# A change to a kernel

A Trainium2 kernel in raw Bass. Each change is traced through the code before it is run; then its result is given, and at the end why.

## The inputs

From the reference program:

~~~python
kernel_name = 'mk_flamingo_gated_d2_seqx_r2_77bf70'
~~~

The reference program's inputs, by name, type and shape:

~~~text
x: float32 [16, 512, 512]
ctx_1024: float32 [16, 120, 512]
g_xattn: float32 [2]
g_ffn: float32 [2]
L0_xattn_Wq: float32 [512, 512]
L0_xattn_bq: float32 [512]
L0_xattn_Wkv: float32 [512, 1024]
L0_xattn_bkv: float32 [1024]
L0_xattn_Wo: float32 [512, 512]
L0_xattn_bo: float32 [512]
L0_ffn_Wg: float32 [512, 512]
L0_ffn_bg: float32 [512]
L0_ffn_We: float32 [8, 512, 512]
L0_ffn_be: float32 [8, 512]
L1_xattn_Wq: float32 [512, 512]
L1_xattn_bq: float32 [512]
L1_ffn_weight: float32 [512, 512]
L1_ffn_bias: float32 [512]
~~~

## The kernel

This version passes the check below. Parts that the changes do not touch are left out, as marked.

~~~python
from contextlib import ExitStack
import concourse.bass as bass
from concourse import mybir
F32 = mybir.dt.float32
F32R = mybir.dt.float32r
BF16 = mybir.dt.bfloat16
U32 = mybir.dt.uint32
I32 = mybir.dt.int32
ALU = mybir.AluOpType
ACT = mybir.ActivationFunctionType
AX_X = mybir.AxisListType.X
P = 128
BATCHES, SEQ, D = 16, 512, 512
KEYS = 120
TILES = SEQ // P
CHUNKS = D // P
HEADS = 16
HEAD = D // HEADS
GROUP = P // HEAD
# ... lines 20 to 26 stand in the diff
        self.nc, self.ctx, self.phase, self.sems = nc, ctx, phase, []
    def sbuf(self, name, shape, dtype=F32):
        return self.ctx.enter_context(self.nc.sbuf_tensor(self.phase + name, shape, dtype))
    def psum(self, name, shape, dtype=F32):
        return self.ctx.enter_context(self.nc.psum_tensor(self.phase + name, shape, dtype))
    def sem(self, name):
        self.sems.append(self.nc.alloc_semaphore(name=self.phase + name))
        return self.sems[-1]
    def clear_semaphores(self):
        self.nc.clear_and_free_semaphores(self.sems)
        self.nc.all_engine_barrier()
def wait(eng, sem, n):
    if not isinstance(n, int) or n > 0:
        eng.wait_ge(sem, n)
def wait_apart(eng, sem, n, passed):
    wait(eng, sem, n)
    if not isinstance(n, int):
        eng.sem_inc(passed, 1)
def three_pass(pe, out, left, right, first=True, last=True, k=P):
# ... lines 46 to 49 left out
def prepare(nc, hold, t, consts):
    with ExitStack() as ctx:
        mem = Memory(nc, ctx, "prepare_")
        raw = [mem.sbuf(f"raw_weight{i}", [P, CHUNKS, D]) for i in range(3)]
# ... lines 54 to 75 left out
        raw_loaded = [mem.sem(f"raw_loaded{i}") for i in range(3)]
        rows_loaded = mem.sem("rows_loaded")
        weight_hi, weight_lo = mem.sem("weight_hi"), mem.sem("weight_lo")
# ... lines 79 to 215 left out
        def _(dve):
# ... lines 217 to 251 left out
            batch(BATCHES - 1, True)
def constants(nc, mem, t):
# ... lines 254 to 261 stand in the diff
    count_own = mem.sbuf("count_own", [P, EXPERTS], I32)
    with nc.Block() as block:
        @block.gpsimd
        def _(pool):
            pool.memset(c["ident"][:], 0.0).then_inc(filled, 1)
            pool.memset(c["ident_half"][:], 0.0).then_inc(filled, 1)
# ... lines 268 to 273 stand in the diff
            for out, source, keep, fill in ((c["ident"], c["ident"], ALU.not_equal, 1.0),
                                            (c["ident_half"], c["ident_half"], ALU.not_equal, 1.0),
                                            (c["before"], c["ones"], ALU.is_gt, 0.0)):
                pool.affine_select(out=out[:], in_=source[:], compare_op=keep, fill=fill, base=0,
                                   pattern=[[1, P]], channel_multiplier=-1).then_inc(c["ready"], 1)
        @block.sync
        def _(sp):
            sp.dma_start(c["gates"][:, 0:2], t["g_xattn"].partition_broadcast(P)).then_inc(gates_loaded, 16)
            sp.dma_start(c["gates"][:, 2:4], t["g_ffn"].partition_broadcast(P)).then_inc(gates_loaded, 16)
        @block.scalar
# ... lines 284 to 290 stand in the diff
        return nc.dram_tensor(name, shape, dtype).ap()
    return {"k0_pairs": table("k0_pairs", [BATCHES, P, 2, CHUNKS, KEYS]),
            "fold_pairs": table("fold_pairs", [BATCHES, P, 2, CHUNKS, KEYS]),
            "v0_rows": table("v0_rows", [BATCHES, KEYS, D]),
# ... lines 295 to 301 stand in the diff
    def __getitem__(self, name):
        k = self.index[name]
        return self.start + k, k % 2
def attend_and_route(nc, hold, t, consts, keep):
    with ExitStack() as ctx:
        mem = Memory(nc, ctx, "attend_")
# ... lines 308 to 310 left out
        stats, moments = mem.sbuf("stats", [P, TILES, 6]), mem.sbuf("moments", [P, TILES, 2])
        spread, istd, offset = [mem.sbuf(n, [P, TILES]) for n in ("spread", "istd", "offset")]
        half = mem.sbuf("half", [P, TILES])
        xn = mem.sbuf("xn", [P, TILES, D])
# ... lines 315 to 323 left out
        x1 = mem.sbuf("x1", [P, TILES, ROW])
# ... lines 325 to 336 left out
        place = mem.sbuf("place", [P, TILES], U32)
        score = mem.psum("score", [P, GROUP, SEQ])
        sums = mem.psum("sums", [P, 2, D])
        turns = mem.psum("turns", [P, 2, CHUNKS, P])
        S = {n: mem.sem(n) for n in (
            "rows_loaded", "row_scaled", "x_loaded", "k_loaded", "v_loaded", "filled", "stats_made",
            "moments_made", "spread_made", "istd_made", "mean_turned", "offset_made", "xn_ready",
            "x_biased", "sum_ready", "sum_done", "turn_ready", "turn_done", "x_hi", "q_hi", "q_stacked0",
# ... lines 345 to 352 stand in the diff
            names = [("query", 2), ("gate", 0), ("query", 3), ("gate", 1), ("gate", 2), ("gate", 3),
                     ("query", 0), ("ranks", 0), ("counts", 0), ("query", 1)] + [("back", i) for i in range(TILES)]
# ... lines 355 to 383 left out
        passed = consts["passed"]
# ... lines 385 to 388 left out
            def load_x(b, odd, start=0):
                wait(sp, S["sum_done"], start)
                sp.dma_start(x[:, odd], t["x"][b].rearrange("(t p) d -> p t d", p=P)).then_inc(S["x_loaded"], 16)
# ... lines 392 to 418 left out
            def iteration(b, odd, s, r, route, attend, prefetch):
                if prefetch:
                    load_x(b + 1, 1 - odd, s.start)
                if attend:
                    stack(b, 2, s)
                    stack(b, 3, s)
                if prefetch:
                    stack(b + 1, 0, s)
                    load_keys(b + 1)
                    stack(b + 1, 1, s)
                    load_values(b + 1)
# ... lines 430 to 622 left out
        def _(dve):
# ... lines 624 to 662 left out
            def tile_stats(b, odd, i):
                if i == 0:
                    dve.wait_ge(S["x_loaded"], 16 * (b + 1))
                    wait(dve, S["xn_ready"], TILES * b)
                dve.bn_stats(stats[:, i, :], x[:, odd, i, :]).then_inc(S["stats_made"], 1)
# ... lines 668 to 691 left out
                dve.tensor_copy(expert[:], expert_u[:]).then_inc(S["expert_made"], 1)
# ... lines 693 to 696 left out
            def place_rows(uses, b):
# ... lines 698 to 706 left out
                dve.tensor_tensor(keep["counts"][:], keep["counts"][:], sums[:, bank, 0:EXPERTS], ALU.add
                                  ).then_inc(S["sum_done"], 1)
                dve.tensor_tensor(rank_own[:], rank[:], one_hot[:], ALU.mult).then_inc(S["rank_picked"], 1)
                dve.wait_ge(S["rank_picked"], b + 1)
                dve.tensor_reduce(rank_sum[:], rank_own[:], AX_X, ALU.add).then_inc(S["rank_summed"], 1)
                dve.wait_ge(S["rank_summed"], b + 1)
# ... lines 713 to 723 stand in the diff
# ... lines 724 to 729 left out
                dve.scalar_tensor_tensor(x1[:, i, 0:D], sums[:, bank, :], consts["gates"][:, 0:1], x[:, odd, i, :],
                                         ALU.mult, ALU.add).then_inc(S["sum_done"], 1)
# ... lines 732 to 740 left out
            dve.tensor_scalar(bo_row[:], bo_row[:], consts["gates"][:, 0:1], None, ALU.mult).then_inc(S["row_scaled"], 1)
# ... lines 742 to 748 left out
            def iteration(b, odd, s, r, route, attend, prefetch):
# ... lines 750 to 810 left out
                if attend:
# ... lines 812 to 818 stand in the diff
            pool.wait_ge(S["filled"], 1)
            def normalize(b, odd):
                wait_apart(pool, S["moments_made"], TILES * (b + 1), passed)
                pool.tensor_scalar(spread[:], moments[:, :, 1], EPS, None, ALU.add).then_inc(S["spread_made"], 1)
                pool.tensor_scalar(offset[:], moments[:, :, 0], -1.0, None, ALU.mult).then_inc(S["mean_turned"], 1)
                pool.wait_ge(S["spread_made"], b + 1)
                pool.tensor_tensor(istd[:], spread[:], half[:], ALU.pow).then_inc(S["istd_made"], 1)
                pool.wait_ge(S["mean_turned"], b + 1)
                pool.wait_ge(S["istd_made"], b + 1)
                pool.tensor_tensor(offset[:], offset[:], istd[:], ALU.mult).then_inc(S["offset_made"], 1)
# ... lines 829 to 839 left out
            def normalize_routed(b, i):
# ... lines 841 to 850 left out
                wait_apart(pool, S["offset1_made"], n, passed)
                pool.tensor_scalar(xn1[:, i, :], x1[:, i, 0:D], x1[:, i, D:D + 1], x1[:, i, D + 1:D + 2],
                                   ALU.mult, ALU.add).then_inc(S["xn1_ready"], 1)
# ... lines 854 to 859 stand in the diff
            normalize(0, 0)
            add_bias(0, 0)
            def iteration(b, odd, s, r, route, attend, prefetch):
                if prefetch:
                    normalize(b + 1, 1 - odd)
                    add_bias(b + 1, 1 - odd)
                if route:
                    scatter(b - 1)
                if attend:
                    for i in range(TILES):
# ... lines 870 to 890 stand in the diff
        x = [mem.sbuf(f"x{i}", [P, ROW]) for i in range(BUFFERS)]
# ... lines 892 to 897 stand in the diff
        raw_loaded = [mem.sem(f"raw_loaded{i}") for i in range(2)]
        rows_loaded, weight_hi, weight_lo = mem.sem("rows_loaded"), mem.sem("weight_hi"), mem.sem("weight_lo")
        loaded = [mem.sem(f"loaded{i}") for i in range(BUFFERS)]
        stored = [mem.sem(f"stored{i}") for i in range(BUFFERS)]
# ... lines 902 to 909 stand in the diff
        def tiles_in_turn(eng, tile):
            rounds = SLOTS // BUFFERS
            for k in range(BUFFERS):
                tile(0, k, BUFFERS)
            with eng.Fori(1, rounds - 1) as i:
                for k in range(BUFFERS):
                    tile(i, k, BUFFERS)
            for k in range(BUFFERS):
                tile(rounds - 1, k, BUFFERS - 1 - k)
        def expert_weights(e):
            return t["L0_ffn_We"][e].rearrange("(c p) n -> p c n", p=P)
# ... lines 921 to 940 stand in the diff
                at = sp.value_load(row_of[0:1, bass.ds(n, 1)], min_val=0, max_val=EXPERTS * (REGION + P) - P)
                return t["routed"][bass.ds(at, P), :]
# ... lines 943 to 964 stand in the diff
# ... lines 965 to 968 left out
            counts = keep["counts"]
# ... lines 970 to 980 left out
            step(dve.tensor_reduce(expert[:], past[:], AX_X, ALU.add), 8)
            step(dve.tensor_tensor(past_rows[:], past[:], wide(stride[:]), ALU.mult), 9)
# ... lines 983 to 1007 stand in the diff
                if left:
                    turn_lo(n + 1, k + 1)
                e = dve.value_load(expert_of[0:1, bass.ds(n, 1)], min_val=0, max_val=EXPERTS - 1)
                dve.wait_ge(summed, n + 1)
# ... lines 1012 to 1021 stand in the diff
                act.wait_ge(raw_loaded[e % 2], 16 * (e // 2 + 1))
                act.activation(w[0][:, e], raw[e % 2][:], ACT.Copy).then_inc(weight_hi, 1)
            def normalize(loads, n, k):
                act.wait_ge(loaded[k], 16 * loads)
                act.activation(xn[k % 2][:], x[k][:, 0:D], ACT.Identity, bias=x[k][:, D + 1:D + 2],
                               scale=x[k][:, D:D + 1]).then_inc(normalized, 1)
# ... lines 1028 to 1033 left out
            def tile(i, k, left):
                n = i * BUFFERS + k
                if left:
                    turn_hi(n + 1, k + 1)
                if left > 1:
                    normalize(i + 1 + (k + 2) // BUFFERS, n + 2, (k + 2) % BUFFERS)
                act.wait_ge(biased, n + 1)
                wait(act, mixed, n - 1)
                act.activation(after[k % 2][:], before[k % 2][:], ACT.Relu).then_inc(clipped, 1)
            tiles_in_turn(act, tile)
        @block.tensor
        def _(pe):
            def turn(n, k):
# ... lines 1047 to 1053 left out
            def tile(i, k, left):
                n = i * BUFFERS + k
                if left:
                    turn(n + 1, k + 1)
                e = pe.value_load(expert_of[0:1, bass.ds(n, 1)], min_val=0, max_val=EXPERTS - 1)
                pe.wait_ge(turned_lo, n + 1)
                wait(pe, biased, n - 1)
                for c in range(CHUNKS):
                    last = three_pass(pe, sums[:, k % 2, :], [h[:, c, :] for h in x_t[k % 2]],
                                      [h[:, bass.ds(e, 1), c, :].squeeze(1) for h in w], c == 0, c == CHUNKS - 1)
                last.then_inc(summed, 1)
# ... lines 1065 to 1067 left out
def quantize_weights(nc, t, consts, keep):
    with ExitStack() as ctx:
        mem = Memory(nc, ctx, "quantize_")
# ... lines 1071 to 1075 left out
        loaded, magnitudes_summed, totalled, thresholds_made, compared, made, turned, kept = [mem.sem(n) for n in (
            "loaded", "magnitudes_summed", "totalled", "thresholds_made", "compared", "made", "turned", "kept")]
        ctx.callback(mem.clear_semaphores)
        with nc.Block() as block:
# ... lines 1080 to 1109 left out
            def _(act):
                for c in range(CHUNKS):
                    act.wait_ge(turned, c + 1)
                    act.activation(keep["ternary_t"][:, c, :], turns[:, c, 0:D], ACT.Copy).then_inc(kept, 1)
                act.wait_ge(kept, CHUNKS)
# ... lines 1115 to 1126 stand in the diff
        x_t = [mem.sbuf(f"x_t_{h}", [P, CHUNKS, SEQ], F32R) for h in ("hi", "lo")]
# ... lines 1128 to 1136 left out
        x3n = [mem.sbuf(f"x3n{i}", [P, D]) for i in range(2)]
        largest = mem.sbuf("largest", [P, TILES])
        score_bank, score_turns, prob_turns = mem.psum("score_bank", [P, SEQ]), mem.psum("score_turns", [P, TILES, P]), \
# ... lines 1140 to 1166 stand in the diff
            def load_keys(b):
# ... lines 1168 to 1176 stand in the diff
                    wait_apart(sp, S["scores_ready"], j + 1, passed)
                    load_bias(j + 1)
                if score:
                    wait_apart(sp, S["attended"], TILES * j, passed)
                    sp.dma_start(values[0:KEYS].bitcast(F32), t["v1_pairs"][j]).then_inc(S["values_loaded"], 16)
# ... lines 1182 to 1196 stand in the diff
                pool.tensor_scalar(spread[:], moments[:, :, 1], EPS, None, ALU.add).then_inc(spread_made, 1)
                pool.tensor_scalar(offset[:], moments[:, :, 0], -1.0, None, ALU.mult).then_inc(mean_turned, 1)
                pool.wait_ge(spread_made, b + 1)
                pool.tensor_tensor(istd[:], spread[:], half[:], ALU.pow).then_inc(istd_made, 1)
# ... lines 1201 to 1231 stand in the diff
            def turn_x(b):
                for i in range(TILES):
                    n = TILES * b + i
                    pe.wait_ge(S["xn_ready"], n + 1)
                    if not (isinstance(n, int) and n < 2):
                        pe.wait_ge(S["turned_lo"], n - 1)
                    for c in range(CHUNKS):
# ... lines 1239 to 1245 stand in the diff
                    wait(pe, S["scores_ready"], j)
# ... lines 1247 to 1275 left out
        def _(act):
            def turn_hi(b):
# ... lines 1278 to 1286 stand in the diff
                    act.wait_ge(S["scored"], j + 1)
                    act.activation(scores[0:KEYS, :], score_bank[0:KEYS, :], ACT.Identity, bias=key_bias[0:KEYS, :],
                                   scale=D ** -0.5).then_inc(S["scores_ready"], 1)
                if turn:
                    turn_hi(j + 1)
                if score:
                    act.wait_ge(S["peak_turned"], j + 1)
                    wait(act, S["probs_turned"], j)
                    wait(act, S["inverted"], j)
# ... lines 1296 to 1308 stand in the diff
                    act.wait_ge(S["probs_turned"], j + 1)
                    wait(act, S["attended"], TILES * j)
                    act.activation(probs_t[0][0:KEYS, :], prob_turns[0:KEYS].rearrange("p i n -> p (i n)"), ACT.Copy
                                   ).then_inc(S["probs_hi"], 1)
# ... lines 1313 to 1327 stand in the diff
                    hi, lo = [h[:, :, i * P:(i + 1) * P] for h in x_t]
# ... lines 1329 to 1338 stand in the diff
                    dve.wait_ge(S["scores_turned"], j + 1)
# ... lines 1340 to 1345 stand in the diff
                    for i in range(TILES):
# ... lines 1347 to 1359 stand in the diff
                        dve.wait_ge(S["x3n_ready"], START + TILES * (j - 2) + i + 1)
                        dve.tensor_reduce(largest[:, i:i + 1], x3n[i % 2][:], AX_X, ALU.max, apply_absolute_value=True
                                          ).then_inc(S["largest_made"], 1)
                    wait_apart(dve, S["offset3_made"], j - 1, passed)
# ... lines 1364 to 1376 left out
                if score:
                    dve.wait_ge(S["weighed"], TILES * (j + 1))
                    wait(dve, S["mixed"], TILES * j)
                    dve.reciprocal(share[:], total[:]).then_inc(S["inverted"], 1)
                    dve.wait_ge(S["inverted"], j + 1)
                    dve.tensor_scalar(gain[:], share[:], consts["gates"][:, 1:2], None, ALU.mult).then_inc(S["gain_made"], 1)
# ... lines 1383 to 1390 stand in the diff
    with ExitStack() as ctx:
        mem = Memory(nc, ctx, "quantized_")
        COUNT = BATCHES * TILES
# ... lines 1394 to 1396 left out
        scale, offset = mem.sbuf("scale", [P, COUNT]), mem.sbuf("offset", [P, COUNT])
# ... lines 1398 to 1402 left out
        S = {n: mem.sem(n) for n in ("row_loaded", "row_scaled", "step", "reduced", "scaled", "rounded", "turned", "turned_kept",
                                     "summed", "biased", "mixed", "stored")}
        passed = consts["passed"]
        def tiles_in_turn(eng, tile):
            for k in range(ROUND):
                tile(k, k, ROUND)
            with eng.Fori(1, COUNT // ROUND - 1) as i:
                for k in range(ROUND):
                    tile(i * ROUND + k, k, ROUND)
# ... lines 1412 to 1418 stand in the diff
            sp.dma_start(bias_row[:], t["L1_ffn_bias"].partition_broadcast(P)).then_inc(S["row_loaded"], 16)
            out = t["out"].rearrange("b (i p) d -> (b i) p d", p=P)
            def tile(n, k, left):
                wait_apart(sp, S["mixed"], n + 1, passed)
                sp.dma_start(out[bass.ds(n, 1)].squeeze(0), row(n)).then_inc(S["stored"], 16)
# ... lines 1424 to 1430 left out
            def tile(n, k, left):
                wait_apart(pool, S["scaled"], n + 1, passed)
                pool.tensor_tensor(row(n), row(n), bias_row[:], ALU.add).then_inc(S["biased"], 1)
# ... lines 1434 to 1438 left out
            dve.tensor_scalar(bias_row[:], bias_row[:], consts["gates"][:, 3:4], None, ALU.mult).then_inc(S["row_scaled"], 1)
            dve.wait_ge(S["reduced"], 1)
            dve.tensor_scalar(unit[:], largest[:], 1 / 127.0, None, ALU.mult).then_inc(S["step"], 1)
# ... lines 1442 to 1461 left out
            def tile(n, k, left):
                if left > 1:
                    scale_tile(n + 2, k + 2)
                dve.wait_ge(S["biased"], n + 1)
                dve.wait_ge(S["summed"], n + 1)
                dve.scalar_tensor_tensor(row(n), sums[:, k % 2, :], gain[:], row(n), ALU.mult, ALU.add
                                         ).then_inc(S["mixed"], 1)
                if left > 1:
                    round_tile(n + 2, k + 2)
# ... lines 1471 to 1481 left out
            def tile(n, k, left):
                if left:
                    turn(n + 1, k + 1)
                pe.wait_ge(S["turned_kept"], n + 1)
                wait(pe, S["mixed"], n - 1)
                for c in range(CHUNKS):
                    last = pe.matmul(sums[:, k % 2, :], whole_t[k % 2][:, c, :], keep["ternary_t"][:, c, :],
                                     start=c == 0, stop=c == CHUNKS - 1)
                last.then_inc(S["summed"], 1)
# ... lines 1491 to 1493 left out
            def tile(n, k, left):
                act.wait_ge(S["turned"], n + 1)
                wait(act, S["summed"], n - 1)
                act.activation(whole_t[k % 2][:], turns[:, k % 2, 0:D].rearrange("p (c n) -> p c n", n=P), ACT.Copy
                               ).then_inc(S["turned_kept"], 1)
            tiles_in_turn(act, tile)
def flamingo(nc, t):
    with ExitStack() as ctx:
# ... lines 1502 to 1508 stand in the diff
        quantize_weights(nc, t, consts, keep)
        with ExitStack() as first:
            weights = Memory(nc, first)
            hold = {n: [weights.sbuf(f"{n}_{h}", [P, CHUNKS, D], F32R) for h in ("hi", "lo")] for n in ("wq", "wo", "wg")}
# ... lines 1513 to 1519 stand in the diff
        'L0_xattn_Wo', 'L0_xattn_bo', 'L0_ffn_Wg', 'L0_ffn_bg', 'L0_ffn_We', 'L0_ffn_be', 'L1_xattn_Wq',
# ... lines 1521 to 1535 left out
~~~

## The check

Each version is built for the chip and then run in the instruction-level simulator with its race detector on. The run must end, and the outputs must be finite and agree with the reference within bounds. A version can fail by a data race, a semaphore race, a deadlock, NaN or inf, wrong values, a read of memory that it has not written, or a refusal by the build. The simulator fills memory that was never written with NaN and refuses most reads of bytes that still belong to an earlier tile. The race detector takes semaphore waits and drains, with what follows from them, as order. Queue order serves between TensorE's matmuls and transposes, except in the row-tile case below; on another engine it does not order a compute instruction's write after an earlier compute instruction's read, whatever the distance. It also counts as data races, when nothing orders them, two engines on one PSUM bank and 32-partition quadrant, reads included; two matmuls from different row tiles of one tiling mode into one bank and quadrant; and two Pool instructions in which different Q7 cores both read or both write the same 16 partitions, the cores being counted from each operand's start partition. A wait on an engine's compute instruction covers its earlier compute instructions. Most reads of SBUF or PSUM bytes last written under another tensor's name are refused, padding included.

## Change 1, to the kernel above

~~~diff
--- before.py
+++ after.py
@@ -20,7 +20,10 @@
 GROUPS = HEADS // GROUP
 EXPERTS = 8
 REGION = BATCHES * SEQ + P
-ROW = D + 3
+ROW = D + 4
+RESULT = D + 2
+SLOTS = BATCHES * TILES + EXPERTS
+RESULTS_AT = SLOTS * P
 EPS = 1e-5
 class Memory:
     def __init__(self, nc, ctx, phase=""):
@@ -254,8 +257,8 @@
     c = {"ident": mem.sbuf("ident", [P, P]), "ident_half": mem.sbuf("ident_half", [P, P], BF16),
          "before": mem.sbuf("before", [P, P], BF16), "ones": mem.sbuf("ones", [P, P], BF16),
          "numbers": mem.sbuf("numbers", [P, EXPERTS]), "own": mem.sbuf("own", [P, EXPERTS]),
-         "gates": mem.sbuf("gates", [P, 4])}
-    c["ready"], filled, c["made"] = mem.sem("constants_ready"), mem.sem("constants_filled"), 6
+         "tokens": mem.sbuf("tokens", [P, BATCHES * TILES], I32), "gates": mem.sbuf("gates", [P, 4])}
+    c["ready"], filled, c["made"] = mem.sem("constants_ready"), mem.sem("constants_filled"), 7
     gates_loaded = mem.sem("gates_loaded")
     c["passed"] = mem.sem("passed")
     count = mem.sbuf("count", [P, EXPERTS], I32)
@@ -268,6 +271,7 @@
             pool.memset(c["ones"][:], 1.0).then_inc(filled, 1)
             pool.iota(count[:], [[1, EXPERTS]], base=0, channel_multiplier=0).then_inc(filled, 1)
             pool.iota(count_own[:], [[REGION, EXPERTS]], base=0, channel_multiplier=1).then_inc(filled, 1)
+            pool.iota(c["tokens"][:], [[P, BATCHES * TILES]], base=RESULTS_AT, channel_multiplier=1).then_inc(c["ready"], 1)
             pool.wait_ge(filled, 5)
             pool.tensor_copy(c["numbers"][:], count[:]).then_inc(c["ready"], 1)
             pool.tensor_copy(c["own"][:], count_own[:]).then_inc(c["ready"], 1)
@@ -284,7 +288,7 @@
         def _(act):
             act.wait_ge(gates_loaded, 32)
             act.activation(c["gates"][:], c["gates"][:], ACT.Tanh).then_inc(c["ready"], 1)
-            act.wait_ge(c["ready"], 6)
+            act.wait_ge(c["ready"], c["made"])
     return c
 def scratch(nc):
     def table(name, shape, dtype=F32):
@@ -295,7 +299,7 @@
             "v1_pairs": table("v1_pairs", [BATCHES, KEYS, 2, D]),
             "fold_biases": table("fold_biases", [BATCHES, KEYS, 1]),
             "routed": table("routed", [(EXPERTS * REGION + EXPERTS * P), ROW]),
-            "results": table("results", [(BATCHES * TILES + EXPERTS) * P, D])}
+            "results": table("results", [RESULTS_AT + BATCHES * SEQ, RESULT])}
 class Uses:
     def __init__(self, start, names):
         self.start, self.index = start, {name: k for k, name in enumerate(names)}
@@ -345,8 +349,8 @@
             "q_stacked1", "scored", "peaked", "shifted", "weighed", "inverted", "v_ready", "out_hi",
             "stats1_made", "moments1_made", "spread1_made", "mean1_turned", "istd1_made", "offset1_made",
             "xn1_ready", "x1_hi", "best_made", "best_turned", "best_found", "massed", "expert_read",
-            "expert_made", "one_hot_made", "chance_made", "rank_picked", "rank_summed", "placed",
-            "place_kept", "counted", "scattered")}
+            "expert_made", "one_hot_made", "chance_made", "token_kept", "rank_picked", "rank_summed", "placed",
+            "counted", "scattered")}
         q_stacked = (S["q_stacked0"], S["q_stacked1"])
         STACK = 16 * 3 * GROUP
         def uses_of_sums(b, route, attend, prefetch):
@@ -713,11 +717,11 @@
                 wait(dve, S["scattered"], 16 * TILES * b)
                 dve.scalar_tensor_tensor(place[:], expert[:], float(REGION), rank_sum[:], ALU.mult, ALU.add
                                          ).then_inc(S["placed"], 1)
-                dve.wait_ge(S["placed"], b + 1)
-                dve.tensor_copy(keep["places"][:, bass.ds(TILES * b, TILES)], place[:]).then_inc(S["place_kept"], 1)
             def chances(b):
                 dve.wait_ge(S["massed"], TILES * (b + 1))
                 dve.reciprocal(chance[:], mass[:]).then_inc(S["chance_made"], 1)
+                dve.tensor_copy(x1[:, :, D + 3].bitcast(I32), consts["tokens"][:, bass.ds(TILES * b, TILES)]
+                                ).then_inc(S["token_kept"], 1)
                 dve.wait_ge(S["chance_made"], 2 * b + 1)
                 dve.tensor_scalar(x1[:, :, D + 2], chance[:], consts["gates"][:, 2:3], None, ALU.mult
                                   ).then_inc(S["chance_made"], 1)
@@ -812,7 +816,6 @@
                     for i in range(TILES):
                         add_up(s, b, odd, i)
             iterations(dve, iteration)
-            dve.wait_ge(S["place_kept"], BATCHES)
         @block.gpsimd
         def _(pool):
             pool.memset(half[:], -0.5).then_inc(S["filled"], 1)
@@ -854,6 +857,7 @@
             def scatter(b):
                 pool.wait_ge(S["placed"], b + 1)
                 wait_apart(pool, S["chance_made"], 2 * (b + 1), passed)
+                wait_apart(pool, S["token_kept"], b + 1, passed)
                 for i in range(TILES):
                     pool.indirect_dma_start(t["routed"], bass.IndirectOffsetOnAxis(ap=place[:, i:i + 1], axis=0),
                                             x1[:, i, :], None).then_inc(S["scattered"], 16)
@@ -870,21 +874,18 @@
                         normalize_routed(b, i)
             iterations(pool, iteration)
             pool.wait_ge(S["scattered"], 16 * TILES * BATCHES)
-PLACES = BATCHES * TILES
-SLOTS = BATCHES * TILES + EXPERTS
 def run_experts(nc, t, consts, keep):
     with ExitStack() as ctx:
         mem = Memory(nc, ctx, "experts_")
-        AHEAD, BUFFERS = 3, 4
+        AHEAD, BUFFERS = 5, 6
         padded, padded_tiles = mem.sbuf("padded", [P, EXPERTS], I32), mem.sbuf("padded_tiles", [P, EXPERTS], I32)
         tiles, ends, stride = [mem.sbuf(n, [P, EXPERTS]) for n in ("tiles", "ends", "stride")]
         slot_i, slot = mem.sbuf("slot_i", [P, SLOTS], I32), mem.sbuf("slot", [P, SLOTS])
         past, past_rows = mem.sbuf("past", [P, SLOTS, EXPERTS]), mem.sbuf("past_rows", [P, SLOTS, EXPERTS])
         expert, row = mem.sbuf("expert", [P, SLOTS]), mem.sbuf("row", [P, SLOTS])
         expert_of, row_of = mem.sbuf("expert_of", [P, SLOTS], I32), mem.sbuf("row_of", [P, SLOTS], I32)
-        routed_at, moved_by = mem.sbuf("routed_at", [P, PLACES]), mem.sbuf("moved_by", [P, PLACES])
-        moves = mem.sbuf("moves", [P, PLACES, EXPERTS - 1])
-        pad_at, zeros = mem.sbuf("pad_at", [P, EXPERTS], U32), mem.sbuf("zeros", [P, ROW])
+        pad_at, pads = mem.sbuf("pad_at", [P, EXPERTS], U32), mem.sbuf("pads", [P, ROW])
+        pad_row, to = mem.sbuf("pad_row", [P, SLOTS], I32), mem.sbuf("to", [P, BUFFERS], U32)
         raw = [mem.sbuf(f"raw{i}", [P, CHUNKS, D]) for i in range(2)]
         w = [mem.sbuf(f"w_{h}", [P, EXPERTS, CHUNKS, D], F32R) for h in ("hi", "lo")]
         be_rows = mem.sbuf("be_rows", [P, EXPERTS, D])
@@ -892,6 +893,8 @@
         xn = [mem.sbuf(f"xn{i}", [P, D]) for i in range(2)]
         x_t = [[mem.sbuf(f"x_t{i}_{h}", [P, CHUNKS, P], F32R) for h in ("hi", "lo")] for i in range(2)]
         before, after = [[mem.sbuf(f"{n}{i}", [P, D]) for i in range(2)] for n in ("before", "after")]
+        stats, moments = mem.sbuf("stats", [P, 6]), mem.sbuf("moments", [P, 2])
+        spread, minus_mean, half = [mem.sbuf(n, [P, 1]) for n in ("spread", "minus_mean", "half")]
         turns, sums = mem.psum("turns", [P, 2, CHUNKS, P]), mem.psum("sums", [P, 2, D])
         planned, slots_made, zeros_made, pads_placed, pads_written = [mem.sem(n) for n in (
             "planned", "slots_made", "zeros_made", "pads_placed", "pads_written")]
@@ -902,8 +905,9 @@
         normalized, turned, turned_hi, turned_lo = [mem.sem(n) for n in (
             "normalized", "turned", "turned_hi", "turned_lo")]
         summed, biased, clipped, mixed = [mem.sem(n) for n in ("summed", "biased", "clipped", "mixed")]
+        stats_made, measured, spread_made, mean_turned, istd_made, offset_made, to_made = [mem.sem(n) for n in (
+            "stats_made", "measured", "spread_made", "mean_turned", "istd_made", "offset_made", "to_made")]
         PLAN = 12
-        moved = mem.sem("moved")
         passed = consts["passed"]
         ctx.callback(mem.clear_semaphores)
         block = ctx.enter_context(nc.Block())
@@ -921,20 +925,34 @@
         @block.gpsimd
         def _(pool):
             pool.iota(slot_i[:], [[1, SLOTS]], base=0, channel_multiplier=0).then_inc(slots_made, 1)
-            pool.memset(zeros[:], 0.0).then_inc(zeros_made, 1)
-            for e in range(2):
-                pool.dma_start(raw[e][:], expert_weights(e)).then_inc(raw_loaded[e], 16)
-            pool.wait_ge(zeros_made, 1)
+            pool.iota(pad_row[:], [[P, SLOTS]], base=0, channel_multiplier=1).then_inc(zeros_made, 1)
+            pool.memset(pads[:], 0.0).then_inc(zeros_made, 1)
+            pool.memset(half[:], -0.5).then_inc(zeros_made, 1)
+            pool.wait_ge(zeros_made, 3)
             for e in range(EXPERTS):
-                pool.dma_start(t["routed"][EXPERTS * REGION + e * P:EXPERTS * REGION + (e + 1) * P, :], zeros[:]
+                pool.dma_start(t["routed"][EXPERTS * REGION + e * P:EXPERTS * REGION + (e + 1) * P, :], pads[:]
                                ).then_inc(pads_written, 16)
             pool.wait_ge(pads_placed, 1)
             for e in range(EXPERTS):
                 pool.indirect_dma_start(t["routed"], bass.IndirectOffsetOnAxis(ap=pad_at[:, e:e + 1], axis=0),
-                                        zeros[:], None).then_inc(pads_written, 16)
-            for e in range(2, EXPERTS):
-                pool.wait_ge(weight_lo, e - 1)
-                pool.dma_start(raw[e % 2][:], expert_weights(e)).then_inc(raw_loaded[e % 2], 16)
+                                        pads[:], None).then_inc(pads_written, 16)
+            def tile(i, k, left):
+                n = i * BUFFERS + k
+                wait_apart(pool, measured, n + 1, passed)
+                pool.tensor_scalar(spread[:], moments[:, 1:2], EPS, None, ALU.add).then_inc(spread_made, 1)
+                pool.tensor_scalar(minus_mean[:], moments[:, 0:1], -1.0, None, ALU.mult).then_inc(mean_turned, 1)
+                pool.wait_ge(spread_made, n + 1)
+                pool.tensor_tensor(x[k][:, D:D + 1], spread[:], half[:], ALU.pow).then_inc(istd_made, 1)
+                pool.wait_ge(mean_turned, n + 1)
+                pool.wait_ge(istd_made, n + 1)
+                pool.tensor_tensor(x[k][:, D + 1:D + 2], minus_mean[:], x[k][:, D:D + 1], ALU.mult).then_inc(offset_made, 1)
+                pool.wait_ge(to_made, n + 1)
+                wait_apart(pool, offset_made, n + 1, passed)
+                pool.indirect_dma_start(t["results"], bass.IndirectOffsetOnAxis(
+                    ap=to[:, k:k + 1], axis=0), x[k][:, 0:RESULT], None).then_inc(stored[k], 16)
+            tiles_in_turn(pool, tile)
+            for k in range(BUFFERS):
+                pool.wait_ge(stored[k], 16 * SLOTS // BUFFERS)
         @block.sync
         def _(sp):
             def place_of(n):
@@ -943,22 +961,21 @@
             def load(n, k):
                 sp.dma_start(x[k][:], place_of(n)).then_inc(loaded[k], 16)
             def tile(i, k, left):
-                n = i * BUFFERS + k
                 if left >= AHEAD:
                     wait_apart(sp, stored[k - 1], 16 * (i + (k > 0)), passed)
-                    load(n + AHEAD, (k + AHEAD) % BUFFERS)
-                wait_apart(sp, mixed, n + 1, passed)
-                sp.dma_start(results[bass.ds(n, 1)].squeeze(0), x[k][:, 0:D]).then_inc(stored[k], 16)
-            results = t["results"].rearrange("(n p) d -> n p d", p=P)
+                    load(i * BUFFERS + k + AHEAD, (k + AHEAD) % BUFFERS)
+            for e in range(2):
+                sp.dma_start(raw[e][:], expert_weights(e)).then_inc(raw_loaded[e], 16)
             for e in range(EXPERTS):
                 sp.dma_start(be_rows[:, e, :], t["L0_ffn_be"][e].partition_broadcast(P)).then_inc(rows_loaded, 16)
+            for e in range(2, EXPERTS):
+                sp.wait_ge(weight_lo, e - 1)
+                sp.dma_start(raw[e % 2][:], expert_weights(e)).then_inc(raw_loaded[e % 2], 16)
             sp.wait_ge(planned, PLAN)
             sp.wait_ge(pads_written, 16 * 2 * EXPERTS)
             for n in range(AHEAD):
                 load(n, n)
             tiles_in_turn(sp, tile)
-            for k in range(BUFFERS):
-                sp.wait_ge(stored[k], 16 * SLOTS // BUFFERS)
         @block.vector
         def _(dve):
             def step(ins, n):
@@ -983,25 +1000,24 @@
             step(dve.tensor_reduce(row[:], past_rows[:], AX_X, ALU.add), 10)
             dve.tensor_scalar(expert_of[:], expert[:], float(EXPERTS - 1), None, ALU.min).then_inc(planned, 1)
             dve.scalar_tensor_tensor(row_of[:], slot[:], float(P), row[:], ALU.mult, ALU.add).then_inc(planned, 1)
-            dve.tensor_copy(routed_at[:], keep["places"][:]).then_inc(moved, 1)
-            dve.wait_ge(moved, 1)
-            for e in range(EXPERTS - 1):
-                dve.tensor_scalar(moves[:, :, e], routed_at[:], float((e + 1) * REGION), stride[:, e:e + 1],
-                                  ALU.is_ge, ALU.mult).then_inc(moved, 1)
-            dve.wait_ge(moved, EXPERTS)
-            dve.tensor_reduce(moved_by[:], moves[:], AX_X, ALU.add).then_inc(moved, 1)
-            dve.wait_ge(moved, EXPERTS + 1)
-            dve.tensor_tensor(keep["places"][:], routed_at[:], moved_by[:], ALU.subtract).then_inc(moved, 1)
-            dve.wait_ge(moved, EXPERTS + 2)
             for e in range(EXPERTS):
                 dve.wait_ge(weight_hi, e + 1)
                 dve.tensor_tensor(w[1][:, e], raw[e % 2][:], w[0][:, e].bitcast(F32), ALU.subtract
                                   ).then_inc(weight_lo, 1)
             dve.wait_ge(rows_loaded, 16 * EXPERTS)
+            dve.wait_ge(zeros_made, 3)
             def turn_lo(n, k):
                 dve.wait_ge(turned_hi, n + 1)
                 hi, lo = x_t[k % 2]
                 dve.tensor_tensor(lo[:], turns[:, k % 2], hi[:].bitcast(F32), ALU.subtract).then_inc(turned_lo, 1)
+            def measure(n, k):
+                dve.wait_ge(mixed, n + 1)
+                dve.bn_stats(stats[:], x[k][:, 0:D]).then_inc(stats_made, 1)
+                dve.tensor_tensor(to[:, k:k + 1], x[k][:, D + 3:D + 4].bitcast(I32), pad_row[:, bass.ds(n, 1)], ALU.max
+                                  ).then_inc(to_made, 1)
+                wait_apart(dve, stats_made, n + 1, passed)
+                wait_apart(dve, offset_made, n, passed)
+                dve.bn_aggr(moments[:], stats[:]).then_inc(measured, 1)
             turn_lo(0, 0)
             def tile(i, k, left):
                 n = i * BUFFERS + k
@@ -1012,10 +1028,13 @@
                 wait(dve, clipped, n - 1)
                 dve.tensor_tensor(before[k % 2][:], sums[:, k % 2, :], be_rows[:, bass.ds(e, 1), :].squeeze(1), ALU.add
                                   ).then_inc(biased, 1)
+                if not (isinstance(n, int) and n == 0):
+                    measure(n - 1, (k - 1) % BUFFERS)
                 dve.wait_ge(clipped, n + 1)
                 dve.scalar_tensor_tensor(x[k][:, 0:D], after[k % 2][:], x[k][:, D + 2:D + 3], x[k][:, 0:D],
                                          ALU.mult, ALU.add).then_inc(mixed, 1)
             tiles_in_turn(dve, tile)
+            measure(SLOTS - 1, BUFFERS - 1)
         @block.scalar
         def _(act):
             for e in range(EXPERTS):
@@ -1115,12 +1134,9 @@
 def attend_context(nc, t, consts, keep, x3):
     with ExitStack() as ctx:
         mem = Memory(nc, ctx, "context_")
-        BUFFERS = 3
-        place = [mem.sbuf(f"place{i}", [P, TILES], U32) for i in range(2)]
-        x = [mem.sbuf(f"x{i}", [P, TILES, D]) for i in range(BUFFERS)]
-        stats, moments = mem.sbuf("stats", [P, TILES, 6]), mem.sbuf("moments", [P, TILES, 2])
+        scales = mem.sbuf("scales", [P, TILES, 2])
         stats3, moments3 = mem.sbuf("stats3", [P, TILES, 6]), mem.sbuf("moments3", [P, TILES, 2])
-        spread, istd, offset, half = [mem.sbuf(n, [P, TILES]) for n in ("spread", "istd", "offset", "half")]
+        half = mem.sbuf("half", [P, TILES])
         spread3 = mem.sbuf("spread3", [P, TILES])
         istd3, offset3 = [[mem.sbuf(f"{n}{i}", [P, TILES]) for i in range(2)] for n in ("istd3_", "offset3_")]
         xn = mem.sbuf("xn", [P, TILES, D])
@@ -1140,27 +1156,29 @@
             mem.psum("prob_turns", [P, TILES, P])
         turns, sums = mem.psum("turns", [P, 2, CHUNKS, P]), mem.psum("sums", [P, 2, D])
         S = {n: mem.sem(n) for n in (
-            "filled", "placed", "gathered", "keys_loaded", "bias_loaded", "values_loaded",
-            "stats_made", "moments_made", "spread_made", "mean_turned", "istd_made", "offset_made", "xn_ready",
+            "filled", "x_loaded", "keys_loaded", "bias_loaded", "values_loaded",
+            "scales_kept", "xn_ready",
             "turned", "turned_hi", "turned_lo", "scored", "scores_ready", "scores_turned", "peaked", "peak_turned",
             "weighed", "probs_turned", "probs_hi", "probs_lo", "inverted", "gain_made", "attended", "mixed",
             "stats3_made", "moments3_made", "spread3_made", "mean3_turned", "istd3_made", "offset3_made",
             "x3n_ready", "largest_made", "largest_kept", "moments3_kept")}
         passed = consts["passed"]
-        LEAD = 2
+        LEAD, AHEAD = 2, 4
         START = 1
         def rounds(eng, iteration):
             def at(j):
-                iteration(j, j, score=j < BATCHES, turn=j + 1 < BATCHES, fetch=j + 2 < BATCHES,
-                          mix=1 <= j <= BATCHES, measure=j >= LEAD)
+                iteration(j, j % 2, load=j + AHEAD < BATCHES, score=j < BATCHES, turn=j + 1 < BATCHES,
+                          fetch=j + 2 < BATCHES, mix=1 <= j <= BATCHES, measure=j >= LEAD)
             for j in range(LEAD):
                 at(j)
-            step = 2 * BUFFERS
-            with eng.Fori(0, (BATCHES - 2 - LEAD) // step) as i:
-                for k in range(step):
-                    iteration(i * step + LEAD + k, LEAD + k, score=True, turn=True, fetch=True, mix=True, measure=True)
-            for j in range(BATCHES - 2, BATCHES + LEAD):
+            with eng.Fori(0, (BATCHES - AHEAD - LEAD) // 2) as i:
+                for k in range(2):
+                    iteration(i * 2 + LEAD + k, k, load=True, score=True, turn=True, fetch=True, mix=True, measure=True)
+            for j in range(BATCHES - AHEAD, BATCHES + LEAD):
                 at(j)
+        def row(n):
+            return x3[:, bass.ds(n, 1), 0:D].squeeze(1)
+        ctx.callback(mem.clear_semaphores)
         block = ctx.enter_context(nc.Block())
         @block.sync
         def _(sp):
@@ -1168,9 +1186,19 @@
                 sp.dma_start(keys[:].bitcast(F32), t["fold_pairs"][b]).then_inc(S["keys_loaded"], 16)
             def load_bias(b):
                 sp.dma_start(key_bias[0:KEYS], t["fold_biases"][b]).then_inc(S["bias_loaded"], 16)
+            def load_x(b):
+                if not (isinstance(b, int) and b < AHEAD):
+                    wait_apart(sp, S["x_loaded"], 16 * (b - 2), passed)
+                sp.dma_start(x3[:, bass.ds(TILES * b, TILES), :], t["results"][bass.ds(RESULTS_AT + SEQ * b, SEQ), :].rearrange(
+                    "(i p) d -> p i d", p=P)).then_inc(S["x_loaded"], 16)
+            load_x(0)
             load_keys(0)
             load_bias(0)
-            def iteration(j, k, score, turn, fetch, mix, measure):
+            for b in range(1, AHEAD):
+                load_x(b)
+            def iteration(j, k, load, score, turn, fetch, mix, measure):
+                if load:
+                    load_x(j + AHEAD)
                 if turn:
                     wait_apart(sp, S["scored"], j + 1, passed)
                     load_keys(j + 1)
@@ -1182,15 +1210,6 @@
             rounds(sp, iteration)
         @block.gpsimd
         def _(pool):
-            def gather(b, k):
-                wait_apart(pool, S["gathered"], 16 * TILES * b, passed)
-                pool.tensor_copy(place[k % 2][:], keep["places"][:, bass.ds(TILES * b, TILES)]).then_inc(S["placed"], 1)
-                wait(pool, S["mixed"], max(TILES * (b - 2), 0) if isinstance(b, int) else TILES * (b - 2))
-                wait_apart(pool, S["placed"], b + 1, passed)
-                for i in range(TILES):
-                    pool.indirect_dma_start(x[k % BUFFERS][:, i, :], None, t["results"],
-                                            bass.IndirectOffsetOnAxis(ap=place[k % 2][:, i:i + 1], axis=0)
-                                            ).then_inc(S["gathered"], 16)
             def scale_of(b, moments, spread, istd, offset, names):
                 moments_made, spread_made, mean_turned, istd_made, offset_made = [S[n] for n in names]
                 wait_apart(pool, moments_made, TILES * (b + 1), passed)
@@ -1201,31 +1220,15 @@
                 pool.wait_ge(mean_turned, b + 1)
                 pool.wait_ge(istd_made, b + 1)
                 pool.tensor_tensor(offset[:], offset[:], istd[:], ALU.mult).then_inc(offset_made, 1)
-            def normalize(b, k):
-                scale_of(b, moments, spread, istd, offset,
-                         ("moments_made", "spread_made", "mean_turned", "istd_made", "offset_made"))
-                wait(pool, S["turned"], TILES * b)
-                wait_apart(pool, S["offset_made"], b + 1, passed)
-                for i in range(TILES):
-                    pool.tensor_scalar(xn[:, i, :], x[k % BUFFERS][:, i, :], istd[:, i:i + 1], offset[:, i:i + 1],
-                                       ALU.mult, ALU.add).then_inc(S["xn_ready"], 1)
             pool.memset(half[:], -0.5).then_inc(S["filled"], 1)
             pool.wait_ge(S["filled"], 1)
-            gather(0, 0)
-            gather(1, 1)
-            normalize(0, 0)
-            normalize(1, 1)
-            def iteration(j, k, score, turn, fetch, mix, measure):
-                if fetch:
-                    gather(j + 2, k + 2)
+            def iteration(j, k, load, score, turn, fetch, mix, measure):
                 if mix:
                     if not (isinstance(j, int) and j < LEAD):
                         wait_apart(pool, S["x3n_ready"], START + TILES * (j - 2), passed)
                         wait_apart(pool, S["moments3_kept"], START + 2 * (j - 2), passed)
                     scale_of(j - 1, moments3, spread3, istd3[(k - 1) % 2], offset3[(k - 1) % 2],
                              ("moments3_made", "spread3_made", "mean3_turned", "istd3_made", "offset3_made"))
-                if fetch:
-                    normalize(j + 2, k + 2)
             rounds(pool, iteration)
         @block.tensor
         def _(pe):
@@ -1239,7 +1242,7 @@
                         last = pe.transpose(turns[:, i % 2, c, :], xn[:, i, c * P:(c + 1) * P], consts["ident"][:])
                     last.then_inc(S["turned"], 1)
             turn_x(0)
-            def iteration(j, k, score, turn, fetch, mix, measure):
+            def iteration(j, k, load, score, turn, fetch, mix, measure):
                 if score:
                     pe.wait_ge(S["turned_lo"], TILES * (j + 1))
                     pe.wait_ge(S["keys_loaded"], 16 * (j + 1))
@@ -1278,9 +1281,17 @@
                 for i in range(TILES):
                     act.wait_ge(S["turned"], TILES * b + i + 1)
                     act.activation(x_t[0][:, :, i * P:(i + 1) * P], turns[:, i % 2], ACT.Copy).then_inc(S["turned_hi"], 1)
+            def normalize(b):
+                for i in range(TILES):
+                    wait(act, S["turned"], TILES * (b - 1) + i + 1)
+                    wait_apart(act, S["scales_kept"], b + 1, passed)
+                    act.activation(xn[:, i, :], row(TILES * b + i), ACT.Identity, bias=scales[:, i, 1:2],
+                                   scale=scales[:, i, 0:1]).then_inc(S["xn_ready"], 1)
             act.sem_inc(S["x3n_ready"], START)
+            normalize(0)
             turn_hi(0)
-            def iteration(j, k, score, turn, fetch, mix, measure):
+            normalize(1)
+            def iteration(j, k, load, score, turn, fetch, mix, measure):
                 if score:
                     act.wait_ge(S["bias_loaded"], 16 * (j + 1))
                     wait(act, S["scores_turned"], j)
@@ -1296,13 +1307,15 @@
                     for i in range(TILES):
                         act.activation(probs[:, i, :], score_turns[:, i, 0:KEYS], ACT.Exp, bias=minus_peak[:, i:i + 1],
                                        accum_out=total[:, i:i + 1]).then_inc(S["weighed"], 1)
+                if fetch:
+                    normalize(j + 2)
                 if measure:
                     for i in range(TILES):
                         n = TILES * (j - 2) + i
                         if not (isinstance(n, int) and n < 2):
                             act.wait_ge(S["largest_made"], START + n - min(i, 1))
                         wait_apart(act, S["offset3_made"], j - 1, passed)
-                        act.activation(x3n[i % 2][:], x3[:, bass.ds(n, 1), :].squeeze(1), ACT.Identity,
+                        act.activation(x3n[i % 2][:], row(n), ACT.Identity,
                                        bias=offset3[k % 2][:, i:i + 1], scale=istd3[k % 2][:, i:i + 1]
                                        ).then_inc(S["x3n_ready"], 1)
                 if score:
@@ -1313,15 +1326,10 @@
             rounds(act, iteration)
         @block.vector
         def _(dve):
-            def tile_stats(b, k):
-                dve.wait_ge(S["gathered"], 16 * TILES * (b + 1))
-                wait(dve, S["mean_turned"], b)
-                wait(dve, S["spread_made"], b)
-                for i in range(TILES):
-                    dve.bn_stats(stats[:, i, :], x[k % BUFFERS][:, i, :]).then_inc(S["stats_made"], 1)
-                for i in range(TILES):
-                    wait_apart(dve, S["stats_made"], TILES * b + i + 1, passed)
-                    dve.bn_aggr(moments[:, i, :], stats[:, i, :]).then_inc(S["moments_made"], 1)
+            def keep_scales(b):
+                wait(dve, S["xn_ready"], TILES * b)
+                wait_apart(dve, S["x_loaded"], 16 * (b + 1), passed)
+                dve.tensor_copy(scales[:], x3[:, bass.ds(TILES * b, TILES), D:RESULT]).then_inc(S["scales_kept"], 1)
             def turn_lo(b):
                 for i in range(TILES):
                     dve.wait_ge(S["turned_hi"], TILES * b + i + 1)
@@ -1329,10 +1337,10 @@
                     dve.tensor_tensor(lo, turns[:, i % 2], hi.bitcast(F32), ALU.subtract).then_inc(S["turned_lo"], 1)
             dve.sem_inc(S["moments3_kept"], START)
             dve.sem_inc(S["largest_made"], START)
-            tile_stats(0, 0)
+            keep_scales(0)
             turn_lo(0)
-            tile_stats(1, 1)
-            def iteration(j, k, score, turn, fetch, mix, measure):
+            keep_scales(1)
+            def iteration(j, k, load, score, turn, fetch, mix, measure):
                 if turn:
                     turn_lo(j + 1)
                 if score:
@@ -1340,6 +1348,8 @@
                     dve.tensor_reduce(peak[:], score_turns[:, :, 0:KEYS], AX_X, ALU.max).then_inc(S["peaked"], 1)
                     dve.wait_ge(S["peaked"], j + 1)
                     dve.tensor_scalar(minus_peak[:], peak[:], -1.0, None, ALU.mult).then_inc(S["peak_turned"], 1)
+                if fetch:
+                    keep_scales(j + 2)
                 if mix:
                     wait(dve, S["spread3_made"], j - 1)
                     wait(dve, S["mean3_turned"], j - 1)
@@ -1347,13 +1357,13 @@
                         n = TILES * (j - 1) + i
                         dve.wait_ge(S["gain_made"], j)
                         dve.wait_ge(S["attended"], n + 1)
-                        out = x3[:, bass.ds(n, 1), :].squeeze(1)
+                        out = row(n)
                         dve.scalar_tensor_tensor(out, sums[:, i % 2, :], gain[:, i:i + 1],
-                                                 x[(k - 1) % BUFFERS][:, i, :], ALU.mult, ALU.add).then_inc(S["mixed"], 1)
+                                                 out, ALU.mult, ALU.add).then_inc(S["mixed"], 1)
                     for i in range(TILES):
                         n = TILES * (j - 1) + i
                         wait_apart(dve, S["mixed"], n + 1, passed)
-                        dve.bn_stats(stats3[:, i, :], x3[:, bass.ds(n, 1), :].squeeze(1)).then_inc(S["stats3_made"], 1)
+                        dve.bn_stats(stats3[:, i, :], row(n)).then_inc(S["stats3_made"], 1)
                 if measure:
                     wait(dve, S["largest_kept"], j - 2 + 1)
                     for i in range(TILES):
@@ -1383,8 +1393,6 @@
                     dve.wait_ge(S["probs_hi"], j + 1)
                     dve.tensor_tensor(probs_t[1][0:KEYS, :], prob_turns[0:KEYS].rearrange("p i n -> p (i n)"),
                                       probs_t[0][0:KEYS, :].bitcast(F32), ALU.subtract).then_inc(S["probs_lo"], 1)
-                if fetch:
-                    tile_stats(j + 2, k + 2)
             dve.memset(keep["largest"][:], 0.0).then_inc(S["largest_kept"], 1)
             rounds(dve, iteration)
 def quantized_layer(nc, t, consts, keep, x3):
@@ -1412,7 +1420,7 @@
             for k in range(ROUND):
                 tile(COUNT - ROUND + k, k, ROUND - 1 - k)
         def row(n):
-            return x3[:, bass.ds(n, 1), :].squeeze(1)
+            return x3[:, bass.ds(n, 1), 0:D].squeeze(1)
         block = ctx.enter_context(nc.Block())
         @block.sync
         def _(sp):
@@ -1502,7 +1510,7 @@
         mem = Memory(nc, ctx)
         t.update(scratch(nc))
         consts = constants(nc, mem, t)
-        keep = {"counts": mem.sbuf("counts", [P, EXPERTS]), "places": mem.sbuf("places", [P, BATCHES * TILES], U32),
+        keep = {"counts": mem.sbuf("counts", [P, EXPERTS]),
                 "w_scale": mem.sbuf("w_scale", [P, 1]), "ternary_t": mem.sbuf("ternary_t", [P, CHUNKS, D], BF16),
                 "istd3": mem.sbuf("istd3", [P, BATCHES * TILES]), "offset3": mem.sbuf("offset3", [P, BATCHES * TILES]),
                 "largest": mem.sbuf("largest", [P, TILES])}
@@ -1513,7 +1521,7 @@
             prepare(nc, hold, t, consts)
             attend_and_route(nc, hold, t, consts, keep)
         run_experts(nc, t, consts, keep)
-        x3 = mem.sbuf("x3", [P, BATCHES * TILES, D])
+        x3 = mem.sbuf("x3", [P, BATCHES * TILES, RESULT])
         attend_context(nc, t, consts, keep, x3)
         quantized_layer(nc, t, consts, keep, x3)
 _INS = ['x', 'ctx_1024', 'g_xattn', 'g_ffn', 'L0_xattn_Wq', 'L0_xattn_bq', 'L0_xattn_Wkv', 'L0_xattn_bkv',
~~~

### Trace

Step 1. The hunks in order.
- ROW becomes D+4; RESULT = 514, SLOTS = 72 and RESULTS_AT = 9216 appear.
- `constants`: a `tokens` I32 tile [P, 64] from an iota; `made` goes 6 to 7; the ACT wait follows it.
- `results`: 9216 + 8192 rows of 514.
- Attend: `token_kept` replaces `place_kept`; the copy to `keep["places"]` goes; `chances` writes tokens into x1 column D+3; `scatter` waits for it.
- Experts: 6 buffers, AHEAD 5, `pads`, `pad_row`, `to`, statistics; Pool normalises and scatters results; weight loads move to SP; DVE gains `measure`.
- Context: gathers and statistics go; `load_x` fills x3 directly, four batches ahead, on one `x_loaded`; ACT normalises from `scales`; a semaphore-clear callback is added.
- x3 rows are 514 wide; `places` goes.

Step 2. Constants. `ready` gets 1 (tokens) + 2 copies + 3 affine_selects + 1 Tanh = 7, which equals `made`. `filled` still reaches 5. Counts agree.

Step 3. Token column. Can the DVE write of x1[:, :, D+3] meet a scatter still reading it? x1 for batch b had to wait on the previous scatter before its 0:D columns were rewritten; those waits are in omitted lines. `dve.wait_ge(S["massed"], TILES * (b + 1))` puts the token write after that batch's x1. Scatter then waits `token_kept, b + 1`. Token values are at most 17407, exact in fp32. The removed `placed` wait on DVE also ordered reads of `expert`; Pool's scatter waits `placed`, and a DVE wait on `scattered` carries that back.

Step 4. Expert-phase space, in bytes per partition. w 131072, raw 16384, be_rows 16384, x 6*2064 = 12384, xn 4096, x_t 8192, before/after 8192, past pair 4608, six slot tables 1728, pads 2064, pad_row 288, to 24, pad_at 32, five small tiles 160, statistics 44: 205652. Constants add 1680 and `keep` 4660, giving 211992. The Trainium skill's SBUF page leaves about 208 KiB, 212992. Rounding each tile to 32 bytes adds about 300. It fits, narrowly.

Step 5. Expert loads. SP tile n loads n+5 into buffer k-1 after `stored[k - 1]`. At i=0, k=0 the count is 0 and tile 5 is a first use. At i=1, k=0 it waits stored[5] >= 16, tile 5's store. In the last round only k=0 has left = 5, loading tile 71. All 72 are loaded. Each buffer has its own `loaded`, with one DMA in flight, so those waits are unambiguous.

Step 6. `measure`. bn_stats(n) overwrites stats read by bn_aggr(n-1). It first waits `mixed, n + 1`, a DVE instruction issued after bn_aggr(n-1), so the read is covered. bn_aggr waits `offset_made, n`, which covers Pool's reads of moments. `to[:, k]` is rewritten six tiles later, after stored[k], the reload and mixed. Pool's spread and minus_mean are covered by `istd_made` and `offset_made`.

Step 7. Does Pool overwrite x[k] columns D and D+1 while ACT still needs them? measured(n) follows mixed, clipped, summed and normalized for n, so no. The scatter waits both statistics and `to_made`. Padding has token 0, so max gives the distinct row n*128+p below 9216; real tokens lie at or above 9216. Pool ends with 16*72/6 = 192 on each `stored`.

Step 8. Expert deadlock? SP at tile n blocks on store n-1, which needs measure(n-1) in DVE tile n. That needs turned data up to n+1 and ACT's normalize up to n+2; SP has loaded through n+4. It moves. Weight loads on SP wait `weight_lo, e - 1`, fed by ACT and DVE without anything later from SP.

Step 9. Context rounds. j = 0, 1 unrolled; Fori runs 5 trips for j = 2..11; then 12..17. load_x(j+4) covers 4..15. keep_scales(b) waits xn_ready 4b, and normalize(b) waits turned 4(b-1)+i+1; turn_x(j+1) comes before normalize(j+2) is needed. No cycle shows.

Step 10. The `x_loaded` counts. SP issues load_x(0), then keys and bias, then `for b in range(1, AHEAD): load_x(b)`. For b < 4 the guard skips every wait. Four HWDGE DMAs are therefore in flight, each adding 16 to one semaphore, 64 in all. DVE meanwhile does `wait_apart(dve, S["x_loaded"], 16 * (b + 1), passed)` with b=0: at least 16. Can only load 0 meet that? The Trainium skill's DMA page says completion is not FIFO per issuing engine and that two DMAs in flight sharing a semaphore can pass an intermediate wait early; it asks for one semaphore per in-flight slot. Increments of loads 1 to 3 can meet the wait for load 0.

Step 11. Does the guard for later batches mend it? load_x(4) waits 16*2 = 32 with loads 0..3 issued and 64 possible; load_x(11) waits 144 with 176 possible. Two full DMAs' worth of increments remain ambiguous, and DVE's waits for 16*(b+1) stay below the total that can be posted. Nothing makes load b+1 wait for load b. The removed gather did just that with `wait_apart(pool, S["gathered"], 16 * TILES * b, passed)`. Keys, bias and values still have one load in flight each.

Step 12. What depends on it: keep_scales reads x3 columns D:514 straight after the wait, and ACT and the later mix read x3 rows on the same strength. The new `ctx.callback(mem.clear_semaphores)` needs final increments such as `largest_kept` ordered before the clear; no finding there.

Step 13. Weighing. Space, token routing, Pool ordering and the rounds close. The one open fault is `x_loaded`: a wait that increments from different loads can meet, present from the first context batch on every schedule. The same gap leaves the x3 reads unordered, but the ambiguous wait is the cause and is likely to be reported first. The remaining doubt is whether loads from one queue are modelled as finishing in order. The forecast is a semaphore race.

Verdict before the run: it fails with a semaphore race (chance of passing: 30 in 100).

### Result

The version failed with a semaphore race.

~~~text
SemaphoreRace: DVE (I-9622) waits for semaphore $105 context_x_loaded >= 16, which can be met by SP (I-8199) (incremented it to 16) and also by SP (I-8204) (incremented it to 64): on hardware the wait may pass after either.
~~~

## Trying a fix

Step 10 found this. DVE I-9622 is `keep_scales(0)`, waiting `context_x_loaded` >= 16; SP I-8199 is `load_x(0)`, SP I-8204 likely `load_x(3)`, whose 16 completes 64. Each load must be ordered behind its predecessor; the later guard, 16*(b-2), has the same slip.

~~~diff
--- before.py
+++ after.py
@@ -1188,6 +1188,5 @@
                 sp.dma_start(key_bias[0:KEYS], t["fold_biases"][b]).then_inc(S["bias_loaded"], 16)
             def load_x(b):
-                if not (isinstance(b, int) and b < AHEAD):
-                    wait_apart(sp, S["x_loaded"], 16 * (b - 2), passed)
+                wait_apart(sp, S["x_loaded"], 16 * b, passed)
                 sp.dma_start(x3[:, bass.ds(TILES * b, TILES), :], t["results"][bass.ds(RESULTS_AT + SEQ * b, SEQ), :].rearrange(
                     "(i p) d -> p i d", p=P)).then_inc(S["x_loaded"], 16)
~~~

Load b now starts only after 16*b, so every uncounted increment follows the counted ones, and DVE's 16*(b+1) can mean only loads 0 to b. Loads still go straight into x3, up to four batches ahead. SP waits only for its own finished loads, so no cycle arises, and neither space nor counts change. The remaining risk is a hidden second fault, such as the new semaphore clear. Chance of passing: 79 in 100.

The patched version passed the check.

The run confirms that ordering each x load behind the previous one removes the race, and no second fault showed; the patched version was not run on a chip. It cures the fault but over-orders: x loads no longer overlap, which a semaphore for each load in flight would not require. Later key, bias and value loads already stood behind the guard's wait in SP's queue; that wait now asks for every earlier x load. "SP waits only for its own finished loads" holds of the changed wait alone: SP also waits on `scored`, `scores_ready` and `attended`.

## Why change 1 failed

The decisive rule is on the Trainium skill's DMA page: DMAs in flight that share a semaphore make a partial count ambiguous. For such DMAs, an increment that a wait did not count is safe only when ordered after that wait or after the increments it counted. Before the change, each gather waited for the full count of the batches before it.

A chip would be exposed too: the page says each of up to 16 engines posts its own +1, completion is not FIFO per issuing engine, and stale partitions were observed on trn2 with such sharing. DVE could copy scales that have not landed. This kernel on a chip: not run.

The trace in hindsight. The forecast was right, and step 10 decided it. Step 11 has one false claim: DVE's waits "stay below the total that can be posted". For b=15 the wait is 16*16 = 256, which equals the total of sixteen loads; for b=14 it is 240 of 256, so the claim holds there. Step 1 is wrong that Pool normalises the results: Pool adds a scale and an offset to each row and scatters it, and ACT normalises in the context phase. Step 8 asks one tile too much of ACT: `measure(n-1)` needs normalize only up to tile n+1, because ACT normalizes tile n+2 after `turn_hi` of tile n+1, and DVE waits for nothing later from ACT before that measure. Its finding of no deadlock stands. The other sums, 32 of 64, 144 of 176 and the space total 211992, recount correctly.

The result settles step 13's doubt whether loads of one queue count as finishing in order: they do not. Step 3 rested on omitted lines; the check found no fault in step 12's clear callback, since the patched version keeps it and passed.

To carry over. When a change prefetches several DMA loads ahead, count how many can be in flight on each semaphore at every wait; a wait that leaves out some of their increments is safe only when each increment left out is ordered after the wait or after the increments that the wait counts.
